# A change to a kernel

A Trainium2 kernel in Tile for eight cores. Each change is traced through the code before it is run; then its result is given, and at the end why.

## The inputs

From the reference program:

~~~python
kernel_name = 'mk_xattn_ffn_d1_seqx_r4_1bff6b'
~~~

The reference program's inputs, by name, type and shape, before any split over the cores:

~~~text
x: bfloat16 [4, 512, 512]
ctx_2048: bfloat16 [4, 512, 512]
L0_xattn_Wq: bfloat16 [512, 512]
L0_xattn_Wk: bfloat16 [512, 512]
L0_xattn_Wv: bfloat16 [512, 512]
L0_ffn_Wr: bfloat16 [512, 7]
L0_ffn_br: bfloat16 [7]
L0_ffn_gate_bias: bfloat16 [7]
L0_ffn_Wup: bfloat16 [7, 512, 512]
L0_ffn_bup: bfloat16 [7, 512]
L0_ffn_Wgate: bfloat16 [7, 512, 512]
L0_ffn_bgate: bfloat16 [7, 512]
L0_ffn_Wdown: bfloat16 [7, 512, 512]
L0_ffn_bdown: bfloat16 [7, 512]
L0_ffn_Wsu: bfloat16 [512, 512]
L0_ffn_bsu: bfloat16 [512]
L0_ffn_Wsg: bfloat16 [512, 512]
L0_ffn_bsg: bfloat16 [512]
L0_ffn_Wsd: bfloat16 [512, 512]
L0_ffn_bsd: bfloat16 [512]
~~~

## The kernel

This version passes the check below. Parts that the changes do not touch are left out, as marked.

~~~python
import contextlib
import ml_dtypes
import numpy as np
import concourse.bass as bass
import concourse.tile as tile
from concourse import mybir
from concourse.libnrt import PhysicalAddress, get_dma_mask_from_physical, logical_to_physical_core_id
BF = mybir.dt.bfloat16
F32 = mybir.dt.float32
AF = mybir.ActivationFunctionType
OP = mybir.AluOpType
AX = mybir.AxisListType
P = 128
NT = 2
NE = 7
IF_E = 2
FLAG_AT = 128.5
def input_shard_spec():
    return {
        "x": (("core_a", "core_b"), "hbm", None),
        "ctx_2048": (("core_a", "core_b"), None, None),
    }
def kernel(tc, ins, outs):
# ... lines 24 to 39 left out
    with es:
# ... lines 41 to 43 left out
        work = es.enter_context(tc.sbuf_pool(name="work", bufs=2))
# ... lines 45 to 51 left out
        def C(shape, dt, name):
            return cpool.tile(shape, dt, name=name)
# ... lines 54 to 58 left out
        ctxT = apool.tile([P, 4, 512], BF, name="ctxT")
        wkK = [apool.tile([P, 4, P], BF, name=f"wkK{i}") for i in range(4)]
        wV = [apool.tile([P, 4, 256], BF, name=f"wV{i}") for i in range(2)]
        wq = [apool.tile([P, 4, P], BF, name="wq0"), apool.tile([P, 4, 384], BF, name="wq1")]
# ... lines 63 to 73 left out
        for e in range(8):
            for lst, nm, snm in ((wu, "L0_ffn_Wup", "L0_ffn_Wsu"), (wg, "L0_ffn_Wgate", "L0_ffn_Wsg"), (wd, "L0_ffn_Wdown", "L0_ffn_Wsd")):
                t = wpool.tile([P, 4, 512], BF, name=f"{nm}{e}")
# ... lines 77 to 82 left out
        Vp = apool.tile([P, 4, 32, 17], BF, name="Vp")
# ... lines 84 to 88 left out
        def mtile(shape, dt, name):
            return psM.tile(shape, dt, name=name, tag="M")
        def warm(n, t=None):
            t = t if t is not None else mtile([P, 512], F32, "warm")
            while n > 0:
                c = min(n, 512)
                nc.tensor.matmul(t[:, 0:c], zer[:, 0:P], zer[:, 0:c], start=True, stop=True)
                n -= c
        Sb = [psS.tile([P, 2, 2, 256], F32, name=f"S{i}") for i in range(2)]
        pvb = [psP.tile([P, 512], F32, name=f"pv{i}") for i in range(2)]
        def bank(b):
            return Sb[b // 2][:, b % 2, :, :].rearrange("p a b -> p (a b)")
# ... lines 101 to 103 left out
        def build_selT():
            nc.vector.tensor_copy(selT[:].rearrange("p c (g i) -> p (c g) i", i=16), cst[0:48, 0:48].unsqueeze(2).to_broadcast([48, 48, 16]))
        st = work.tile([P, NT, 6], F32, name="lnst")
        mv = work.tile([P, NT, 2], F32, name="lnmv")
# ... lines 108 to 111 left out
        rs1 = work.tile([P, NT], F32, name="rs1")
# ... lines 113 to 125 left out
        gb = C([P, 2, NE], BF, "gb")
# ... lines 127 to 130 left out
        xnT = apool.tile([P, 4, 256], BF, name="xnT")
        xn = [awork.tile([P, 512], BF, name="xn", tag="xn") for _ in range(NT)]
        for t in range(NT):
            nc.vector.tensor_scalar(xn[t][:], xt[:, t, :], mv[:, t, 0:1], rs1[:, t:t + 1], op0=OP.subtract, op1=OP.mult)
        def xn_tr(t, eng):
            pt = mtile([P, 4, P], BF, "pt")
            for k in range(4):
                nc.tensor.transpose(pt[:, k, :], xn[t][:, k * P:(k + 1) * P], ident[:])
            eng(xnT[:, :, t * P:(t + 1) * P], pt[:])
        KT = [apool.tile([P, 512], BF, name=f"KT{j}") for j in range(4)]
        Qm = {}
        kr, qr, sk, sq, pks, psss, rsbs, prs = {}, {}, {}, {}, {}, {}, {}, {}
        def k_mm(j, k, dst=None):
            if k == 0:
                pks[j] = dst if dst is not None else mtile([P, 512], F32, "pk")[:]
            nc.tensor.matmul(pks[j], wkK[j][:, k, :], ctxT[:, k, :], start=(k == 0), stop=(k == 3))
        def k_ev(j, eng=None):
            kr[j] = awork.tile([P, 512], BF, name="kr", tag="kr", bufs=3)
            sk[j] = awork.tile([P, 512], BF, name="sk", tag="sk", bufs=2)
            (eng or nc.vector.tensor_copy)(kr[j][:], pks[j])
            (nc.gpsimd if j else nc.vector).tensor_tensor(sk[j][:], kr[j][:], kr[j][:], op=OP.mult)
        def q_mm(j, k, dst=None):
            if k == 0:
                pks[("q", j)] = dst if dst is not None else mtile([P, 256], F32, "pq")[:]
            lw = wq[0][:, k, :] if j == 0 else wq[1][:, k, (j - 1) * P:j * P]
            nc.tensor.matmul(pks[("q", j)], lw, xnT[:, k, :], start=(k == 0), stop=(k == 3))
        def q_ev(j, act=False):
            pq = pks[("q", j)]
            qr[j] = awork.tile([P, 256], BF, name="qr", tag="qr", bufs=3)
            sq[j] = awork.tile([P, 256], BF, name="sq", tag="sq", bufs=2)
            if act:
                nc.scalar.activation(sq[j][:], pq, AF.Square)
                nc.scalar.copy(qr[j][:], pq)
            else:
                nc.vector.tensor_copy(qr[j][:], pq)
                nc.vector.tensor_tensor(sq[j][:], qr[j][:], qr[j][:], op=OP.mult)
        def ssq_mm(j, c, dst=None):
            if c == 0:
                psss[j] = dst if dst is not None else mtile([P, P], F32, "pss")[:]
            src = sk[j][:, c * P:(c + 1) * P] if c < 4 else sq[j][:, (c - 4) * P:(c - 3) * P]
            nc.tensor.matmul(psss[j], selw[:, 40 - 8 * c:168 - 8 * c], src, start=(c == 0), stop=(c == 5))
        def rsq(j):
            rsbs[j] = awork.tile([48, P], BF, name="rsb", tag="rsb")
            rs = awork.tile([48, P], F32, name="rs", tag="rs", bufs=1)
            nc.scalar.activation(rs[:], psss[j][0:48, :], AF.Ln, bias=beps[0:48, 0:1])
            nc.scalar.activation(rsbs[j][:], rs[:], AF.Exp, scale=-0.5)
        def bcast(j, dst, c):
            nc.tensor.matmul(dst, selT[0:48, c, :], rsbs[j][:], start=True, stop=True)
        def scale_mm(j):
            b = prs[("b", j)] = mtile([P, 512], F32, "pra")
            for c in range(4):
                bcast(j, b[:, c * P:(c + 1) * P], c)
        def scale_mm2(j, dst=None):
            a = prs[j] = dst if dst is not None else mtile([P, 256], F32, "prb")[:]
            for c in (4, 5):
                bcast(j, a[:, (c - 4) * P:(c - 3) * P], c)
        def kt_ev(j, c0=0, c1_=512):
            nc.vector.tensor_tensor(KT[j][:, c0:c1_], kr[j][:, c0:c1_], prs[("b", j)][:, c0:c1_], op=OP.mult)
        def qm_ev(j, Ts, act=False):
            T0, T1 = Ts[0], Ts[-1] + 1
            if T0 == 0:
                Qm[j] = apool.tile([P, NT, 4, P], BF, name="Qm", tag="Qm", bufs=2)
            nc.vector.tensor_tensor(qr[j][:, T0 * P:T1 * P], qr[j][:, T0 * P:T1 * P], prs[j][:, T0 * P:T1 * P], op=OP.mult)
            for m in range(4):
                if act and m >= 2:
                    nc.scalar.activation(Qm[j][:, T0, m, :], qr[j][:, T0 * P:T1 * P], AF.Copy, scale=cst[:, 136 + m:137 + m])
                    continue
                nc.vector.tensor_scalar(Qm[j][:, T0:T1, m, :], qr[j][:, T0 * P:T1 * P].rearrange("p (t q) -> p t q", q=P), cst[:, 136 + m:137 + m], None, op0=OP.mult)
        pvhs = {}
        def v_mm(half, mt, k, dst=None):
            if k == 0:
                pvhs[(half, mt)] = dst if dst is not None else mtile([P, 256], F32, "pvh")
            nc.tensor.matmul(pvhs[(half, mt)][:, 0:256], ctxT[:, k, mt * P:(mt + 1) * P], wV[half][:, k, :], start=(k == 0), stop=(k == 3))
        def v_ev(half, mt, eng=None):
            (eng or nc.vector.tensor_copy)(Vp[:, mt, half * 16:half * 16 + 16, 0:16], pvhs[(half, mt)][:, 0:256].rearrange("p (h d) -> p h d", d=16))
        def u_k(j):
            return [(512, lambda k=k: k_mm(j, k)) for k in range(4)] + [(0, lambda: k_ev(j))]
        def u_q(j):
            return [(256, lambda k=k: q_mm(j, k)) for k in range(4)] + [(0, lambda: q_ev(j))]
        def u_v(half, mt):
            return [(256, lambda k=k: v_mm(half, mt, k)) for k in range(4)] + [(0, lambda: v_ev(half, mt))]
        def u_ssq(j):
            return [(128, lambda c=c: ssq_mm(j, c)) for c in range(6)] + [(0, lambda: deferred.append(lambda: rsq(j)))]
        def u_scale(j):
            return [(512, lambda: scale_mm(j)), (0, lambda: kt_ev(j)), (256, lambda: scale_mm2(j)), (0, lambda: qm_ev(j, (0, 1)))]
        x2 = C([P, NT, 512], F32, "x2")
        xh = [C([P, 512], BF, f"xh{t}") for t in range(NT)]
        x2T = [C([P, 4, P], BF, f"x2T{t}") for t in range(NT)]
        order = [(T, j) for j in range(4) for T in range(NT)]
        steps = [(T, j, mt) for (T, j) in order for mt in range(4)]
        pps, pvt = {}, {}
        def emit_S(i):
            T, j, mt = steps[i]
            for g in range(2):
                nc.tensor.matmul(Sb[i % 2][:, g, :, :].rearrange("p a b -> p (a b)"), KT[j][64 * g:64 * g + 64, mt * P:(mt + 1) * P],
                                 Qm[j][64 * g:64 * g + 64, T, :, :], start=True, stop=True)
        def emit_exp(i):
            pps[i] = awork.tile([P, 2, 4, P], BF, name="pp", tag="pp", bufs=3)
            nc.scalar.activation(pps[i][:].rearrange("p a b q -> p (a b q)"), Sb[i % 2][:].rearrange("p a b q -> p (a b q)"), AF.Exp, scale=0.25)
        def emit_PV(i):
            T, j, mt = steps[i]
            if (T, j // 2) not in pvt:
                pvt[(T, j // 2)] = pvb[T]
                nc.tensor.matmul(pvt[(T, j // 2)][:], zer[:, 0:P], zer[:], start=True, stop=False, skip_group_check=True)
            pv = pvt[(T, j // 2)]
            for g in range(2):
                for m in range(4):
                    h = 8 * j + 4 * g + m
                    nc.tensor.matmul(pv[:, (h % 16) * 17:(h % 16) * 17 + 17], pps[i][:, g, m, :], Vp[:, mt, h, :], start=False, stop=False, skip_group_check=True)
        st2 = [C([P, 4, 6], F32, f"st2_{t}") for t in range(NT)]
        xhl = [apool.tile([P, 2, 512], BF, name=f"xhl{t}") for t in range(NT)]
        nst = [0, 0]
        rza = C([P, NT, 32], F32, "rza")
        def post(T, c0, w):
            nh, h0 = w // 16, c0 // 16 % 16
            hs = slice(c0, c0 + w)
            pvv = pvb[T][:, h0 * 17:(h0 + nh) * 17].rearrange("p (h c) -> p h c", c=17)
            rz = rza[:, T, c0 // 16:c0 // 16 + nh]
            ns = nst[T]
            nst[T] += 1
            x2s, hi = x2[:, T, hs], xhl[T][:, 0, hs]
            return [
                lambda: nc.vector.reciprocal(rz, pvv[:, :, 16]),
                lambda: nc.vector.tensor_tensor(x2s.rearrange("p (h d) -> p h d", d=16), pvv[:, :, 0:16], rz.unsqueeze(2).to_broadcast([P, nh, 16]), op=OP.mult),
                lambda: nc.vector.tensor_tensor(x2s, x2s, xt[:, T, hs], op=OP.add),
                lambda: nc.vector.tensor_copy(hi, x2s),
                lambda: nc.vector.bn_stats(st2[T][:, ns, :], x2s),
                lambda: nc.vector.tensor_tensor(xhl[T][:, 1, hs], x2s, hi, op=OP.subtract),
            ]
        gx = {}
        def gate_tr(T, ks, eng):
            pt = mtile([P, 4, P], BF, "ptg")
            n_ = 2 * len(ks)
            for i, k in enumerate(ks):
                for hl in range(2):
                    nc.tensor.transpose(pt[:, 2 * i + hl, :], xhl[T][:, hl, k * P:(k + 1) * P], ident[:])
            g = work.tile([P, n_, P], BF, name="gx", tag=f"gx{n_}", bufs=4 if n_ == 2 else 2)
            for i, k in enumerate(ks):
                gx[(T, k)] = g[:, 2 * i:2 * i + 2, :]
            eng(g[:, 0:n_, :], pt[:, 0:n_, :])
        mv2, rs2, nmr, pgs, tgb = {}, {}, {}, {}, {}
        def ln2_stat(T):
            mv2[T] = work.tile([P, 2], F32, name="mv2", tag="mv2")
            nc.vector.bn_aggr(mv2[T][:], st2[T][:, 0:nst[T], :].rearrange("p a b -> p (a b)"))
        def ln2_rstd(T):
            rs2[T] = work.tile([P, 1], F32, name="rs2", tag="rs2")
            nc.scalar.activation(rs2[T][:], mv2[T][:, 1:2], AF.Ln, bias=beps[:, 1:2])
            nc.scalar.activation(rs2[T][:], rs2[T][:], AF.Exp, scale=-0.5)
        def ln2_nmr(T):
            nmr[T] = work.tile([P, 1], F32, name="nmr", tag="nmr")
            nc.vector.tensor_scalar(nmr[T][:], mv2[T][:, 0:1], rs2[T][:], -1.0, op0=OP.mult, op1=OP.mult)
        def ln2_apply(T):
            nc.scalar.activation(xh[T][:], x2[:, T, :], AF.Identity, scale=rs2[T][:], bias=nmr[T][:])
        def ln2_tr(T, eng):
            pt = mtile([P, 4, P], BF, "pt2")
            for k in range(4):
                nc.tensor.transpose(pt[:, k, :], xh[T][:, k * P:(k + 1) * P], ident[:])
            eng(x2T[T][:], pt[:])
        csum, gbs = C([P, NE], F32, "csum"), C([P, NE], F32, "gbs")
        def gate_off(T):
            tgb[T] = work.tile([P, 2, NE], F32, name="tgb", tag="tgb")
            nc.vector.scalar_tensor_tensor(tgb[T][:, 0, :], csum[:], nmr[T][:], gbs[:], op0=OP.mult, op1=OP.add)
            nc.vector.scalar_tensor_tensor(tgb[T][:, 1, :], csum[:], nmr[T][:], gb[:, 0, :], op0=OP.mult, op1=OP.add)
        def gate_mm(T, ks=(0, 1, 2, 3)):
            if 0 in ks:
                pgs[T] = mtile([P, 8], F32, "pg")
            for k in ks:
                for hl in range(2):
                    nc.tensor.matmul(pgs[T][:, 0:NE], gx[(T, k)][:, hl, :], wr[:, k, :], start=(k == 0 and hl == 0), stop=(k == 3 and hl == 1))
        mk, gmt, pen2, prob, gbt, m8t, posm, gt = {}, {}, {}, {}, {}, {}, {}, {}
        def top2(T):
            gbi = gbt[T] = work.tile([P, 8], F32, name="gbi", tag="gbi")
            nc.gpsimd.memset(gbi[:, 7:8], -3.0e38)
            nc.vector.scalar_tensor_tensor(gbi[:, 0:NE], pgs[T][:, 0:NE], rs2[T][:], tgb[T][:, 0, :], op0=OP.mult, op1=OP.add)
            m8 = m8t[T] = work.tile([P, 8], F32, name="m8", tag="m8")
            nc.vector.max(m8[:], gbi[:])
            mk[T] = C([P, NE], BF, f"mk{T}")
            nc.vector.tensor_scalar(mk[T][:], gbi[:, 0:NE], m8[:, 1:2], None, op0=OP.is_ge)
            pen2[T] = C([P, NE], F32, f"pen2_{T}")
            nc.vector.tensor_scalar(pen2[T][:], gbi[:, 0:NE], m8[:, 1:2], 1000.0, op0=OP.is_lt, op1=OP.mult)
            g = gt[T] = work.tile([P, 8], F32, name="g", tag="g")
            nc.vector.scalar_tensor_tensor(g[:, 0:NE], pgs[T][:, 0:NE], rs2[T][:], tgb[T][:, 1, :], op0=OP.mult, op1=OP.add)
        def top2b(T):
            pen = work.tile([P, 8], F32, name="pen", tag="pen")
            nc.vector.tensor_scalar(pen[:, 0:NE], gbt[T][:, 0:NE], m8t[T][:, 1:2], -1.0e30, op0=OP.is_lt, op1=OP.mult)
            gm = gmt[T] = work.tile([P, 8], F32, name="gm", tag="gm")
            nc.vector.tensor_tensor(gm[:, 0:NE], gt[T][:, 0:NE], pen[:, 0:NE], op=OP.add)
            nmx = work.tile([P, 1], F32, name="nmx", tag="nmx")
            nc.vector.tensor_reduce(nmx[:], gm[:, 0:NE], axis=AX.X, op=OP.max, negate=True)
            ex = gt[(T, "ex")] = work.tile([P, 8], F32, name="ex", tag="ex")
            se = gt[(T, "se")] = work.tile([P, 1], F32, name="se", tag="se")
            nc.scalar.activation(ex[:, 0:NE], gm[:, 0:NE], AF.Exp, bias=nmx[:], accum_out=se[:])
        def probs(T):
            rse = work.tile([P, 1], F32, name="rse", tag="rse")
            nc.vector.reciprocal(rse[:], gt[(T, "se")][:])
            prob[T] = C([P, 8], F32, f"prob{T}")
            nc.gpsimd.memset(prob[T][:, 7:8], 1.0)
            nc.vector.tensor_scalar(prob[T][:, 0:NE], gt[(T, "ex")][:, 0:NE], rse[:], None, op0=OP.mult)
        OH = [C([P, NE, P], BF, f"OH{t}") for t in range(NT)]
        LT, ones, iot = cst2[:, 0:128], cst2[:, 128:256], cst2[:, 256:384]
        bT = C([P, 4, 16], F32, "bT")
        def positions(T):
            pp_ = mtile([P, 8], F32, "ppos")
            nc.tensor.matmul(pp_[:, 0:NE], LT, mk[T][:], start=True, stop=(T == 0))
            if T == 1:
                nc.tensor.matmul(pp_[:, 0:NE], ones, mk[0][:], start=False, stop=True)
            posm[T] = C([P, NE], F32, f"posm{T}")
            nc.vector.tensor_tensor(posm[T][:], pp_[:, 0:NE], pen2[T][:], op=OP.add)
        def onehot(T, e, eng=None):
            (eng or nc.vector).tensor_scalar(OH[T][:, e - 1, :], iot, posm[T][:, e - 1:e], None, op0=OP.is_equal)
        def misc_consts():
            nc.vector.tensor_tensor(gbs[:], gb[:, 0, :], gb[:, 1, :], op=OP.add)
            pcs = mtile([P, 8], F32, "pcs")
            for k in range(4):
                nc.tensor.matmul(pcs[:, 0:NE], ones, wr[:, k, :], start=(k == 0), stop=(k == 3))
            nc.vector.tensor_copy(csum[:], pcs[:, 0:NE])
            ptb = mtile([P, 4, 16], BF, "ptb")
            for k in range(4):
                nc.tensor.transpose(ptb[:, k, :], brow[:, k * P:(k + 1) * P], ident[0:16, 0:16])
            nc.vector.tensor_copy(bT[:], ptb[:])
        pus, phs, uTs, hbs, gTs, ths, aas = {}, {}, {}, {}, {}, {}, {}
        def up_mm(e, key, rhs, alloc, its=(0, 1, 2, 3)):
            if 0 in its:
                pus[key] = alloc("pu")
            for it in its:
                for k in range(4):
                    nc.tensor.matmul(pus[key][:, it * P:(it + 1) * P], wu[e][:, k, it * P:(it + 1) * P], rhs[:, k, :], start=(k == 0), stop=(k == 3))
        def up_ev(e, key):
            uTs[key] = u = work.tile([P, 4, P], BF, name="uT", tag="uT", bufs=3)
            nc.vector.tensor_tensor(u[:], pus[key].rearrange("p (a b) -> p a b", b=P), bT[:, :, e:e + 1].to_broadcast([P, 4, P]), op=OP.add)
        def up_act(e, key):
            uTs[key] = u = work.tile([P, 4, P], BF, name="uT", tag="uT", bufs=3)
            for it in range(4):
                nc.scalar.activation(u[:, it, :], pus[key][:, it * P:(it + 1) * P], AF.Identity, bias=bT[:, it, e:e + 1])
        def gate_half(e, key, ih, alloc):
            u = uTs[key]
            phs[(key, ih)] = ph = alloc("ph")
            for i2 in range(2):
                it = 2 * ih + i2
                for k in range(4):
                    nc.tensor.matmul(ph[:, i2 * P:(i2 + 1) * P], wg[e][:, k, it * P:(it + 1) * P], u[:, k, :], start=(k == 0), stop=(k == 3))
        def gate_ev(e, key, ih):
            if ih == 0:
                hbs[key] = work.tile([P, 4, P], BF, name="hb", tag="hb", bufs=3)
            sl = slice(2 * ih, 2 * ih + 2)
            nc.vector.tensor_tensor(hbs[key][:, sl, :], phs[(key, ih)][:, 0:256].rearrange("p (a b) -> p a b", b=P),
                                    bT[:, sl, 8 + e:9 + e].to_broadcast([P, 2, P]), op=OP.add)
        def act_th(key, ih):
            if ih == 0:
                ths[key] = work.tile([P, 4, P], BF, name="th", tag="th")
            sl = slice(2 * ih, 2 * ih + 2)
            nc.scalar.activation(ths[key][:, sl, :], hbs[key][:, sl, :], AF.Tanh, scale=0.5)
        def act_a(key):
            aas[key] = work.tile([P, 4, P], BF, name="aa", tag="aa")
            nc.vector.tensor_tensor(aas[key][:], hbs[key][:], uTs[key][:], op=OP.mult)
        def act_g(key, ih):
            th = ths[key]
            if ih == 0:
                gTs[key] = C([P, 4, P], BF, f"gT{key}")
            sl = slice(2 * ih, 2 * ih + 2)
            nc.vector.tensor_scalar(th[:, sl, :], th[:, sl, :], 0.5, 0.5, op0=OP.mult, op1=OP.add)
            nc.vector.tensor_tensor(gTs[key][:, sl, :], aas[key][:, sl, :], th[:, sl, :], op=OP.mult)
        xss = {}
        def gather(e):
            pgx = mtile([P, 4, P], F32, "pgx")
            for k in range(4):
                for T in range(NT):
                    nc.tensor.matmul(pgx[:, k, :], xh[T][:, k * P:(k + 1) * P], OH[T][:, e - 1, :], start=(T == 0), stop=(T == 1))
            xss[e] = work.tile([P, 4, P], BF, name="xs", tag="xs")
            nc.scalar.copy(xss[e][:], pgx[:])
        def m_alloc(name):
            return mtile([P, 512], F32, name)[:]
        def guard():
            ok = work.tile([P, 64], F32, name="ok", tag="ok", bufs=1)
            bad = work.tile([P, 64], BF, name="bad", tag="bad", bufs=1)
            rzf = rza[:].rearrange("p t h -> p (t h)")
            nc.gpsimd.tensor_scalar(ok[:], rzf, 1.0e-9, None, op0=OP.is_ge)
            nc.gpsimd.tensor_scalar(bad[:], rzf, 1.0e6, None, op0=OP.is_le)
            nc.gpsimd.tensor_tensor(ok[:], ok[:], bad[:], op=OP.mult)
            nc.gpsimd.tensor_scalar(bad[:], ok[:], 0.5, 1000.0, op0=OP.is_lt, op1=OP.mult)
            return bad
        def guard_mm(bad):
            pf = pvb[1][0:1, :]
            nc.tensor.matmul(pf[:, 0:NE], ones[:, 0:1], mk[0][:], start=True, stop=False)
            nc.tensor.matmul(pf[:, 0:NE], ones[:, 0:1], mk[1][:], start=False, stop=True)
            nc.tensor.matmul(pf[:, NE:NE + 64], ones[:, 0:1], bad[:], start=True, stop=True)
            return pf
        def guard_flag(pf):
            mx = work.tile([1, 1], F32, name="fmx", tag="fmx", bufs=1)
            nc.vector.tensor_reduce(mx[:], pf[:, 0:NE + 64], axis=AX.X, op=OP.max)
            flag = C([1, 1], mybir.dt.int32, "flag")
            nc.vector.tensor_scalar(flag[:], mx[:], FLAG_AT, None, op0=OP.is_gt)
            return flag
        def slow_arm(neutral):
            for t_ in neutral:
                nc.gpsimd.memset(t_, 0.0)
            with tc.sbuf_pool(name="slow", bufs=1) as sp, tc.tile_pool(name="slowd", bufs=1, space=bass.MemoryType.DRAM) as dp:
                def T_(shape, dt, nm):
                    return sp.tile(shape, dt, name=nm, tag=nm)
                def tr(dst, src, n_=4):
                    pt = mtile([P, 4, P], BF, "spt")
                    for k in range(n_):
                        nc.tensor.transpose(pt[:, k, :], src(k), ident[:])
                    nc.scalar.copy(dst, pt[:, 0:n_, :])
                def rstd(v, eps, scale=1.0):
                    nc.scalar.activation(v, v, AF.Ln, bias=eps, scale=scale)
                    nc.scalar.activation(v, v, AF.Exp, scale=-0.5)
                def layernorm(dst, src):
                    a, m = T_([P, 6], F32, "la"), T_([P, 2], F32, "lm")
                    nc.vector.bn_stats(a[:], src)
                    nc.vector.bn_aggr(m[:], a[:])
                    rstd(m[:, 1:2], beps[:, 1:2])
                    nc.vector.tensor_scalar(dst, src, m[:, 0:1], m[:, 1:2], op0=OP.subtract, op1=OP.mult)
                def proj(lhs, rhs):
                    ps = mtile([P, 512], F32, "sproj")
                    for k in range(4):
                        nc.tensor.matmul(ps[:], lhs(k), rhs(k), start=(k == 0), stop=(k == 3))
                    return ps[:]
                rd = dp.tile([18 * P, 512], BF, name="rd")
                ws = dp.tile([3, 8, 512, 512], BF, name="ws")
# ... lines 451 to 463 left out
                KQ = T_([P, 4, 768], BF, "KQ")
                KQf = KQ[:].rearrange("p j c -> p (j c)")
                V = T_([P, 6, 512], BF, "V")
# ... lines 467 to 487 left out
                with tc.For_i(0, 64, 1, hint_engines=()) as i:
# ... lines 489 to 506 left out
                    nc.vector.reciprocal(nm[:, 1:2], nm[:, 1:2])
                    nc.vector.scalar_tensor_tensor(x2f[:, bass.ds(i * 16, 16)], po[:], nm[:, 1:2], xtf[:, bass.ds(i * 16, 16)], op0=OP.mult, op1=OP.add)
                with tc.For_i(0, NT, 1, hint_engines=()) as T:
                    res = T_([P, 512], F32, "sq_")
# ... lines 511 to 515 left out
                    tr(hT[0][:], lambda k: hb[:, k * P:(k + 1) * P])
                    nc.vector.tensor_tensor(f[:], f[:], hb[:], op=OP.subtract)
                    hl = T_([P, 512], BF, "xb2")
                    nc.scalar.copy(hl[:], f[:])
                    tr(hT[1][:], lambda k: hl[:, k * P:(k + 1) * P])
                    pg = mtile([P, 8], F32, "spg")
                    for i in range(2):
                        for k in range(4):
                            nc.tensor.matmul(pg[:, 0:NE], hT[i][:, k, :], wr[:, k, :], start=(i == 0 and k == 0), stop=(i == 1 and k == 3))
                    lg, bi, m8 = (T_([P, 8], F32, nm_) for nm_ in ("s_lg", "s_bi", "s_m8"))
                    pr, z = T_([P, 9], F32, "s_pr"), T_([P, 2], F32, "nm")
                    nc.gpsimd.memset(bi[:], -3.0e38)
                    nc.gpsimd.memset(pr[:], 1.0)
                    nc.vector.tensor_tensor(lg[:, 0:NE], pg[:, 0:NE], gb[:, 0, :], op=OP.add)
                    nc.vector.tensor_tensor(bi[:, 0:NE], lg[:, 0:NE], gb[:, 1, :], op=OP.add)
                    nc.vector.max(m8[:], bi[:])
                    nc.vector.tensor_scalar(bi[:, 0:NE], bi[:, 0:NE], m8[:, 1:2], -1.0e30, op0=OP.is_lt, op1=OP.mult)
                    nc.vector.tensor_tensor(lg[:, 0:NE], lg[:, 0:NE], bi[:, 0:NE], op=OP.add)
                    nc.vector.tensor_reduce(z[:, 0:1], lg[:, 0:NE], axis=AX.X, op=OP.max, negate=True)
                    nc.scalar.activation(pr[:, 1:8], lg[:, 0:NE], AF.Exp, bias=z[:, 0:1], accum_out=z[:, 1:2])
                    nc.vector.reciprocal(z[:, 1:2], z[:, 1:2])
                    nc.vector.tensor_scalar(pr[:, 1:8], pr[:, 1:8], z[:, 1:2], None, op0=OP.mult)
                    pb = T_([P, 8], BF, "s_pb")
                    nc.scalar.copy(pb[:], pr[:, 1:9])
                    ppt = mtile([8, P], BF, "s_ppt")
                    nc.tensor.transpose(ppt[:], pb[:], ident[:])
                    pbT = T_([8, P], BF, "s_pbT")
                    nc.scalar.copy(pbT[:], ppt[:])
                    po = mtile([P, 512], F32, "s_po")
                    nc.tensor.matmul(po[:], pbT[:], bd[:], start=True, stop=True)
                    nc.vector.tensor_tensor(res[:], res[:], po[:], op=OP.add)
                    with tc.For_i(0, 8, 1, hint_engines=()) as e:
                        w_ = dT[:].rearrange("p k c -> p (k c)")[:, 0:12 * 512].rearrange("p (a c) -> p a c", c=512)
                        for k in range(3):
                            nc.sync.dma_start(out=w_[:, 4 * k:4 * k + 4, :], in_=ws[k, bass.ds(e, 1)].rearrange("o (t p) i -> p (o t) i", p=P))
                        bb = T_([P, 4, 2], F32, "bb")
                        nc.gpsimd.tensor_copy(bb[:, :, 0:1], bT[:, :, bass.ds(e, 1)])
                        nc.gpsimd.tensor_copy(bb[:, :, 1:2], bT[:, :, bass.ds(e + 8, 1)])
                        pe = T_([P, 1], F32, "pe")
                        nc.gpsimd.tensor_copy(pe[:], pr[:, bass.ds(e, 1)])
                        u, h2, th = (T_([P, 4, P], BF, nm_) for nm_ in ("s_u", "s_hb", "s_th"))
                        def dense(dst, src, k0, b):
                            t1 = T_([P, 512], BF, "xb")
                            nc.scalar.copy(t1[:], proj(lambda k: src[:, k, :], lambda k: w_[:, k0 + k, :]))
                            pt = mtile([P, 4, P], BF, "spt")
                            for k in range(4):
                                nc.tensor.transpose(pt[:, k, :], t1[:, k * P:(k + 1) * P], ident[:])
                            nc.vector.tensor_tensor(dst[:], pt[:], bb[:, :, b:b + 1].to_broadcast([P, 4, P]), op=OP.add)
                        dense(u, hT[0], 0, 0)
                        dense(h2, u, 4, 1)
                        nc.scalar.activation(th[:], h2[:], AF.Tanh, scale=0.5)
                        nc.vector.tensor_scalar(th[:], th[:], 0.5, 0.5, op0=OP.mult, op1=OP.add)
                        nc.vector.tensor_tensor(h2[:], h2[:], u[:], op=OP.mult)
                        nc.vector.tensor_tensor(h2[:], h2[:], th[:], op=OP.mult)
                        nc.vector.scalar_tensor_tensor(res[:], proj(lambda k: h2[:, k, :], lambda k: w_[:, 8 + k, :]), pe[:], res[:], op0=OP.mult, op1=OP.add)
                    nc.vector.tensor_copy(x2f[:, bass.ds(T * 512, 512)], res[:])
                nc.tensor.matmul(accs[0], zer[:, 0:P], zer[:, 0:256], start=True, stop=False, skip_group_check=True)
        xn_tr(0, nc.scalar.copy)
        nc.vector.tensor_scalar(selw[:, 40:48], cst[:, P:P + 8], 1.0 / 16, None, op0=OP.mult)
        build_selT()
# ... lines 576 to 579 left out
        for k in range(4):
            q_mm(0, k, bank(1)[:, 0:256])
        q_ev(0, act=True)
        warm(512, pvb[1])
        for c in range(6):
            ssq_mm(0, c, bank(2)[:, 0:P])
# ... lines 586 to 589 left out
        scale_mm(0)
        qm_ev(0, (0,), act=True)
        kt_ev(0, 0, 128)
        kt_ev(0, 128, 512)
        for k in range(4):
            v_mm(0, 0, k, pvb[1])
        qm_ev(0, (1,))
        k_ev(1, nc.scalar.copy)
        v_ev(0, 0)
        emit_S(0)
        for k in range(4):
            v_mm(0, 1, k, pvb[0])
        v_ev(0, 1)
        def tr_item(T, ks):
            return [(256 * len(ks), lambda: gate_tr(T, ks, nc.vector.tensor_copy))]
        cur = [0]
        def wpv(n_):
            while n_ > 0:
                c = min(n_, 240)
                nc.tensor.matmul(pvb[cur[0]][:, 272:272 + c], zer[:, 0:P], zer[:, 0:c], start=False, stop=False, skip_group_check=True)
                n_ -= c
        def W(n_):
            return [(n_, lambda: wpv(n_))]
        queue = u_v(0, 2) + u_q(1) + u_v(0, 3) + u_ssq(1) + W(256) + u_scale(1) + W(256) + u_q(2)
        queue += u_k(2) + u_v(1, 0) + u_ssq(2) + u_v(1, 1) + u_scale(2) + u_v(1, 2) + u_v(1, 3) + u_k(3) + u_q(3)
        queue += u_ssq(3) + tr_item(0, (0, 1)) + tr_item(1, (0, 1)) + u_scale(3)
        posts = {12: (0, 0, 256), 16: (1, 0, 256), 20: (0, 256, 128), 24: (1, 256, 128)}
        late = {
            24: [lambda: gate_tr(0, (2,), nc.vector.tensor_copy), lambda: wpv(256)],
            25: [lambda: wpv(256), misc_consts],
            26: [lambda: wpv(480)],
            27: [lambda: gate_tr(1, (2,), nc.vector.tensor_copy), lambda: wpv(256)],
            28: [lambda: wpv(480)] + post(0, 384, 128) + [lambda: ln2_stat(0)],
            29: [lambda: gate_tr(0, (3,), nc.vector.tensor_copy), lambda: wpv(256)],
            30: [lambda: gate_mm(0), lambda: wpv(480)],
            31: [lambda: ln2_rstd(0), lambda: ln2_nmr(0), lambda: ln2_apply(0), lambda: wpv(480)],
        }
        n = len(steps)
        deferred = []
        bg = []
        done = 0
        for i in range(n):
            emit_exp(i)
            while deferred:
                deferred.pop(0)()
            if i + 1 < n:
                emit_S(i + 1)
            if i >= 1:
                emit_PV(i - 1)
            cur[0] = steps[max(i - 1, 0)][0]
            if i in late:
                assert not queue
                for f in late[i]:
                    f()
            else:
                target = 1024 * (i + 1) if i < 6 else 6144 + 870 * (i - 5)
                cur[0] = steps[max(i - 1, 0)][0]
                while queue and (done < target - 100 or queue[0][0] == 0):
                    c, f = queue.pop(0)
                    f()
                    done += c
                if done < target - 200:
                    wpv(target - done)
                    done = target
            if i in posts:
                bg.extend(post(*posts[i]))
            for _ in range(3):
                if bg:
                    bg.pop(0)()
        emit_PV(n - 1)
        psS_cm.__exit__(None, None, None)
        psE = es.enter_context(tc.psum_pool(name="psE", bufs=1))
        banks = [psE.tile([P, 512], F32, name=f"bk{i}") for i in range(4)]
        for f in post(1, 384, 128):
            f()
        ln2_stat(1)
        warm(512, banks[3])
        ln2_tr(0, nc.scalar.copy)
        ln2_rstd(1)
        gate_tr(1, (3,), nc.vector.tensor_copy)
        ln2_nmr(1)
        up_mm(0, "s0", x2T[0], lambda name: banks[0][:])
        gate_off(1)
        ln2_apply(1)
        gate_mm(1)
        nc.scalar.preload_act_table_set("exp_and_others")
        gate_off(0)
        top2(0)
        top2(1)
        positions(0)
        positions(1)
        onehot(0, 1)
        onehot(1, 1)
        up_ev(0, "s0")
        gather(1)
        ln2_tr(1, nc.scalar.copy)
        gate_half(0, "s0", 0, lambda name: banks[1][:])
        top2b(0)
        gate_half(0, "s0", 1, lambda name: banks[2][:])
        gate_ev(0, "s0", 0)
        gate_ev(0, "s0", 1)
        probs(0)
        top2b(1)
        onehot(0, 2)
        onehot(1, 2)
        for t in range(NT):
            onehot(t, 3, nc.gpsimd)
        ea.close()
        pieces = [(0, 0), (0, 256), (1, 0), (1, 256)]
        accs = [pvb[0][:, 0:256], banks[1][:, 0:256], banks[2][:, 0:256], banks[3][:, 0:256]]
        def acc_mm(piece, lhsT, rhs, start=False):
            nc.tensor.matmul(accs[piece], lhsT, rhs, start=start, stop=False, skip_group_check=True)
        def down_shared(piece):
            T, c0 = pieces[piece]
            for k in range(4):
                acc_mm(piece, gTs[f"s{T}"][:, k, :], wd[0][:, k, c0:c0 + 256], start=(k == 0))
        pTb = {}
        pbs = {}
        def bias_pb(T):
            pbs[T] = work.tile([P, 8], BF, name="pb", tag="pb")
            nc.gpsimd.tensor_copy(pbs[T][:], prob[T][:])
        def bias_prep(T):
            pb = pbs[T]
            ppt = mtile([8, P], BF, "ppt")
            nc.tensor.transpose(ppt[:], pb[:], ident[:])
            pTb[T] = C([8, P], BF, f"pTb{T}")
            nc.scalar.copy(pTb[T][:], ppt[:])
        def bias_out(piece):
            T, c0 = pieces[piece]
            acc_mm(piece, pTb[T][:], bd[:, c0:c0 + 256])
        OHw, pTe, ys = {}, {}, {}
        def comb_w(e):
            for T in range(NT):
                OHw[(T, e)] = w = work.tile([P, P], BF, name="ohw", tag="ohw", bufs=4)
                nc.gpsimd.tensor_scalar(w[:], iot, posm[T][:, e - 1:e], prob[T][:, e - 1:e], op0=OP.is_equal, op1=OP.mult)
        def comb_t(e):
            pt = mtile([P, 2, P], BF, "ptc")
            for T in range(NT):
                nc.tensor.transpose(pt[:, T, :], OHw[(T, e)][:], ident[:])
            pTe[e] = C([P, 2, P], BF, f"pTe{e}")
            nc.scalar.copy(pTe[e][:], pt[:])
        ypool = es.enter_context(tc.sbuf_pool(name="ypool", bufs=1))
        def down(e, half=None):
            py = pvb[1]
            if e not in ys:
                ys[e] = ypool.tile([P, 512], BF, name=f"y{e}")
            cs = slice(0, 512) if half is None else slice(256 * half, 256 * half + 256)
            for k in range(4):
                nc.tensor.matmul(py[:, cs], gTs[e][:, k, :], wd[e][:, k, cs], start=(k == 0), stop=(k == 3))
            nc.scalar.copy(ys[e][:, cs], py[:, cs])
        def combine(e, piece):
            T, c0 = pieces[piece]
            acc_mm(piece, pTe[e][:, T, :], ys[e][:, c0:c0 + 256])
        def U(name):
            return banks[0][:]
        H = (lambda name: banks[1][:], lambda name: banks[2][:])
        badt = guard()
        act_a("s0")
        act_th("s0", 0)
        act_th("s0", 1)
        up_mm(0, "s1", x2T[1], lambda name: banks[3][:])
        act_g("s0", 0)
        act_g("s0", 1)
        up_ev(0, "s1")
        probs(1)
        pflag = guard_mm(badt)
        for e in range(1, 8):
            up_mm(e, e, xss[e], U)
            up_ev(e, e)
            if e < 7:
                gather(e + 1)
            if e == IF_E:
                flag = nc.values_load(flag_t[0:1, 0:1], min_val=0, max_val=1)
                with tc.If(flag > 0, preferred_fallthrough_block=False):
                    slow_arm([uTs[e][:], xss[e + 1][:], xh[0][:], xh[1][:], prob[0][:], prob[1][:]] + [g_[:] for g_ in gTs.values()]
                             + [y_[:] for y_ in ys.values()] + [p_[:] for p_ in pTe.values()])
            if e == 1:
                down_shared(0)
                for ih in range(2):
                    gate_half(0, "s1", ih, H[ih])
                    gate_ev(0, "s1", ih)
                    act_th("s1", ih)
# ... lines 772 to 777 left out
            if e < 5:
                for t in range(NT):
                    onehot(t, e + 3, nc.gpsimd)
            comb_w(e)
            for ih in range(2):
                gate_half(e, e, ih, H[ih])
                gate_ev(e, e, ih)
                act_th(e, ih)
# ... lines 786 to 799 left out
        ob = [opool.tile([P, 256], BF, name=f"ob{i}") for i in range(4)]
        every = [opool.tile([P, 7, 256], BF, name=f"every{i}") for i in range(4)]
        def finish_piece(i):
            T, c0 = pieces[i]
            nc.vector.tensor_tensor(ob[i][:], accs[i], x2[:, T, c0:c0 + 256], op=OP.add)
        for i in range(1, 4):
# ... lines 806 to 839 left out
~~~

## The check

Each version is built for the chip and then run in the instruction-level simulator with its race detector on. The run must end, and the outputs must be finite and agree with the reference within bounds. A version can fail by a data race, a semaphore race, a deadlock, NaN or inf, wrong values, a read of memory that it has not written, or a refusal by the build. The simulator fills memory that was never written with NaN and refuses most reads of bytes that still belong to an earlier tile. Tile gives a tile its slot at its first write; tiles of one tag take their slots in the order in which the code first writes them, while other ready work may be reordered; a deadlock over slots is found when the kernel is built.

## Change 1, to the kernel above

~~~diff
--- before.py
+++ after.py
@@ -241,7 +241,7 @@
         xhl = [apool.tile([P, 2, 512], BF, name=f"xhl{t}") for t in range(NT)]
         nst = [0, 0]
         rza = C([P, NT, 32], F32, "rza")
-        def post(T, c0, w):
+        def post(T, c0, w, hi_eng=None):
             nh, h0 = w // 16, c0 // 16 % 16
             hs = slice(c0, c0 + w)
             pvv = pvb[T][:, h0 * 17:(h0 + nh) * 17].rearrange("p (h c) -> p h c", c=17)
@@ -253,7 +253,7 @@
                 lambda: nc.vector.reciprocal(rz, pvv[:, :, 16]),
                 lambda: nc.vector.tensor_tensor(x2s.rearrange("p (h d) -> p h d", d=16), pvv[:, :, 0:16], rz.unsqueeze(2).to_broadcast([P, nh, 16]), op=OP.mult),
                 lambda: nc.vector.tensor_tensor(x2s, x2s, xt[:, T, hs], op=OP.add),
-                lambda: nc.vector.tensor_copy(hi, x2s),
+                lambda: (hi_eng or nc.vector.tensor_copy)(hi, x2s),
                 lambda: nc.vector.bn_stats(st2[T][:, ns, :], x2s),
                 lambda: nc.vector.tensor_tensor(xhl[T][:, 1, hs], x2s, hi, op=OP.subtract),
             ]
@@ -276,21 +276,27 @@
             rs2[T] = work.tile([P, 1], F32, name="rs2", tag="rs2")
             nc.scalar.activation(rs2[T][:], mv2[T][:, 1:2], AF.Ln, bias=beps[:, 1:2])
             nc.scalar.activation(rs2[T][:], rs2[T][:], AF.Exp, scale=-0.5)
-        def ln2_nmr(T):
+        def ln2_nmr(T, eng=None):
             nmr[T] = work.tile([P, 1], F32, name="nmr", tag="nmr")
-            nc.vector.tensor_scalar(nmr[T][:], mv2[T][:, 0:1], rs2[T][:], -1.0, op0=OP.mult, op1=OP.mult)
+            (eng or nc.vector).tensor_scalar(nmr[T][:], mv2[T][:, 0:1], rs2[T][:], -1.0, op0=OP.mult, op1=OP.mult)
         def ln2_apply(T):
             nc.scalar.activation(xh[T][:], x2[:, T, :], AF.Identity, scale=rs2[T][:], bias=nmr[T][:])
+        def ln2_apply_v(T):
+            nc.vector.tensor_scalar(xh[T][:], x2[:, T, :], mv2[T][:, 0:1], rs2[T][:], op0=OP.subtract, op1=OP.mult)
         def ln2_tr(T, eng):
             pt = mtile([P, 4, P], BF, "pt2")
             for k in range(4):
                 nc.tensor.transpose(pt[:, k, :], xh[T][:, k * P:(k + 1) * P], ident[:])
             eng(x2T[T][:], pt[:])
         csum, gbs = C([P, NE], F32, "csum"), C([P, NE], F32, "gbs")
-        def gate_off(T):
-            tgb[T] = work.tile([P, 2, NE], F32, name="tgb", tag="tgb")
-            nc.vector.scalar_tensor_tensor(tgb[T][:, 0, :], csum[:], nmr[T][:], gbs[:], op0=OP.mult, op1=OP.add)
-            nc.vector.scalar_tensor_tensor(tgb[T][:, 1, :], csum[:], nmr[T][:], gb[:, 0, :], op0=OP.mult, op1=OP.add)
+        def gate_off(T, i, eng):
+            if i == 0:
+                tgb[T] = work.tile([P, 2, NE], F32, name="tgb", tag="tgb")
+            if eng is nc.gpsimd:
+                eng.tensor_scalar(tgb[T][:, i, :], csum[:], nmr[T][:], None, op0=OP.mult)
+                eng.tensor_tensor(tgb[T][:, i, :], tgb[T][:, i, :], (gbs, gb[:, 0])[i][:], op=OP.add)
+                return
+            eng.scalar_tensor_tensor(tgb[T][:, i, :], csum[:], nmr[T][:], (gbs, gb[:, 0])[i][:], op0=OP.mult, op1=OP.add)
         def gate_mm(T, ks=(0, 1, 2, 3)):
             if 0 in ks:
                 pgs[T] = mtile([P, 8], F32, "pg")
@@ -329,13 +335,15 @@
         OH = [C([P, NE, P], BF, f"OH{t}") for t in range(NT)]
         LT, ones, iot = cst2[:, 0:128], cst2[:, 128:256], cst2[:, 256:384]
         bT = C([P, 4, 16], F32, "bT")
-        def positions(T):
-            pp_ = mtile([P, 8], F32, "ppos")
-            nc.tensor.matmul(pp_[:, 0:NE], LT, mk[T][:], start=True, stop=(T == 0))
+        ppos = {}
+        def positions_mm(T):
+            pp_ = ppos[T] = mtile([P, 8], F32, "ppos")
             if T == 1:
-                nc.tensor.matmul(pp_[:, 0:NE], ones, mk[0][:], start=False, stop=True)
+                nc.tensor.matmul(pp_[:, 0:NE], ones, mk[0][:], start=True, stop=False)
+            nc.tensor.matmul(pp_[:, 0:NE], LT, mk[T][:], start=(T == 0), stop=True)
+        def positions_ev(T):
             posm[T] = C([P, NE], F32, f"posm{T}")
-            nc.vector.tensor_tensor(posm[T][:], pp_[:, 0:NE], pen2[T][:], op=OP.add)
+            nc.vector.tensor_tensor(posm[T][:], ppos[T][:, 0:NE], pen2[T][:], op=OP.add)
         def onehot(T, e, eng=None):
             (eng or nc.vector).tensor_scalar(OH[T][:, e - 1, :], iot, posm[T][:, e - 1:e], None, op0=OP.is_equal)
         def misc_consts():
@@ -614,15 +622,17 @@
         queue += u_k(2) + u_v(1, 0) + u_ssq(2) + u_v(1, 1) + u_scale(2) + u_v(1, 2) + u_v(1, 3) + u_k(3) + u_q(3)
         queue += u_ssq(3) + tr_item(0, (0, 1)) + tr_item(1, (0, 1)) + u_scale(3)
         posts = {12: (0, 0, 256), 16: (1, 0, 256), 20: (0, 256, 128), 24: (1, 256, 128)}
+        p0 = post(0, 384, 128)
         late = {
             24: [lambda: gate_tr(0, (2,), nc.vector.tensor_copy), lambda: wpv(256)],
             25: [lambda: wpv(256), misc_consts],
             26: [lambda: wpv(480)],
             27: [lambda: gate_tr(1, (2,), nc.vector.tensor_copy), lambda: wpv(256)],
-            28: [lambda: wpv(480)] + post(0, 384, 128) + [lambda: ln2_stat(0)],
-            29: [lambda: gate_tr(0, (3,), nc.vector.tensor_copy), lambda: wpv(256)],
-            30: [lambda: gate_mm(0), lambda: wpv(480)],
-            31: [lambda: ln2_rstd(0), lambda: ln2_nmr(0), lambda: ln2_apply(0), lambda: wpv(480)],
+            28: [lambda: wpv(480)] + [p0[i] for i in (0, 1, 2, 4)] + [lambda: ln2_stat(0), p0[3], p0[5]],
+            29: [lambda: wpv(480)],
+            30: [lambda: ln2_rstd(0), lambda: wpv(240), lambda: gate_tr(0, (3,), nc.vector.tensor_copy), lambda: ln2_nmr(0, nc.gpsimd),
+                 lambda: gate_off(0, 0, nc.gpsimd), lambda: gate_off(0, 1, nc.gpsimd), lambda: ln2_apply_v(0)],
+            31: [lambda: gate_mm(0), lambda: wpv(480), lambda: ln2_tr(0, nc.scalar.copy), lambda: top2(0), lambda: wpv(240)],
         }
         n = len(steps)
         deferred = []
@@ -660,37 +670,39 @@
         psS_cm.__exit__(None, None, None)
         psE = es.enter_context(tc.psum_pool(name="psE", bufs=1))
         banks = [psE.tile([P, 512], F32, name=f"bk{i}") for i in range(4)]
-        for f in post(1, 384, 128):
-            f()
+        p1 = post(1, 384, 128, nc.scalar.copy)
+        positions_mm(0)
+        for i in (0, 1, 2, 3, 4):
+            p1[i]()
         ln2_stat(1)
-        warm(512, banks[3])
-        ln2_tr(0, nc.scalar.copy)
         ln2_rstd(1)
+        p1[5]()
+        warm(256, banks[3])
+        up_mm(0, "s0", x2T[0], lambda name: banks[0][:])
+        positions_ev(0)
         gate_tr(1, (3,), nc.vector.tensor_copy)
+        up_act(0, "s0")
         ln2_nmr(1)
-        up_mm(0, "s0", x2T[0], lambda name: banks[0][:])
-        gate_off(1)
+        gate_off(1, 0, nc.vector)
+        gate_mm(1)
+        gate_off(1, 1, nc.vector)
         ln2_apply(1)
-        gate_mm(1)
         nc.scalar.preload_act_table_set("exp_and_others")
-        gate_off(0)
-        top2(0)
+        gate_half(0, "s0", 0, lambda name: banks[1][:])
         top2(1)
-        positions(0)
-        positions(1)
-        onehot(0, 1)
+        positions_mm(1)
+        positions_ev(1)
+        gate_half(0, "s0", 1, lambda name: banks[2][:])
+        onehot(0, 1, nc.gpsimd)
         onehot(1, 1)
-        up_ev(0, "s0")
+        onehot(0, 2, nc.gpsimd)
         gather(1)
         ln2_tr(1, nc.scalar.copy)
-        gate_half(0, "s0", 0, lambda name: banks[1][:])
         top2b(0)
-        gate_half(0, "s0", 1, lambda name: banks[2][:])
         gate_ev(0, "s0", 0)
         gate_ev(0, "s0", 1)
         probs(0)
         top2b(1)
-        onehot(0, 2)
         onehot(1, 2)
         for t in range(NT):
             onehot(t, 3, nc.gpsimd)
~~~

### Trace

1. Hunks in diff order.
 - `post` gains `hi_eng`; it touches the write of `xhl[T][:, 0, hs]`.
 - `ln2_nmr` gains `eng`. `ln2_apply_v` is new and writes `xh[T]` from `x2`, `mv2`, `rs2`.
 - `gate_off(T, i, eng)` writes one row of `tgb[T]` [P,2,7]; on GpSimd it uses two instructions.
 - `positions` splits into `positions_mm` (tag M, `ppos`) and `positions_ev` (`posm`), with the T=1 matmuls swapped.
 - `late` 28 to 31: `p0` is reordered; `gate_tr(0,(3,))` moves to 30; `gate_mm(0)`, `ln2_tr(0)`, `top2(0)` land in 31.
 - Tail: `p1` uses a ScalarE copy, `up_act` replaces `up_ev` for s0, `gate_half` comes earlier, and three one-hots change place or engine.

2. `post`. `ns = nst[T]` is taken when `post` is called. `p0 = post(0, 384, 128)` runs before the loop, so it gets ns=0; the calls at i=12 and i=20 get 1 and 2. The old call sat in the `late` dictionary, which was also evaluated before the loop, so the numbering is the same. At 28, `ln2_stat(0)` reads `st2[0][:, 0:3, :]`. Slots 1 and 2 were written from `bg`, three items a trip, finished by i=21; slot 0 comes from `p0[4]`, placed before `ln2_stat(0)`. All three are written.

3. Is `hi` written before the readers under the new order? At 28 the list is 0, 1, 2, 4, stat, 3, 5. `p0[5]` subtracts `hi` after `p0[3]` writes it. The transposes of columns 384:512 are in `gate_tr(0, (3,), ...)` at 30. For T=1, `p1[3]` is `nc.scalar.copy(hi, x2s)`, and `p1[5]` on VectorE follows in program order after `ln2_rstd(1)`. This is now a cross-engine dependency, and Tile records it as a read after write. `gate_tr(1, (3,), ...)` comes after `p1[5]`. Closed.

4. Are the PV sums complete? Steps 24 to 27 are T=0, j=3; `emit_PV(27)` is emitted at i=28 ahead of the `late` items. `emit_PV(31)` is emitted after the loop and before `p1`. The `wpv` fillers write zeros with `start=False` at columns 272 and up, past the 16*17=272 used, so `wpv(240)` ends at 512, the bank end. Sums are untouched.

5. GpSimd path at 30: `ln2_rstd(0)` on ScalarE writes `rs2[0]`; `ln2_nmr(0, nc.gpsimd)` reads `mv2[0]` and `rs2[0]`, all SBUF fp32. `gate_off(0, 0, ...)` allocates `tgb[0]`, writes `csum*nmr` into row 0, then adds `gbs[:]` in place. Row 1 adds `gb[:, 0][:]`, shape [P,7], bf16. `csum` and `gbs` come from `misc_consts` at 25. No operand is in PSUM, which the Trainium skill's PSUM page forbids to GpSimd. Each core reads only its own partitions, and Tile supplies the waits. The arithmetic equals the old fused form up to rounding.

6. Does `eng is nc.gpsimd` choose the right branch? Both sides name the same attribute of `nc`; if it is one stored object, the two-instruction branch is taken. How the builder stores it is not printed. If the test were false, `scalar_tensor_tensor` would go to GpSimd, whose legality the Trainium skill does not settle. A residual doubt only.

7. `ln2_apply_v(0)`: `x2 - mean`, times rstd, with two [P,1] scalars both fp32, satisfying the Vector page's shared-dtype rule. The result equals `rstd*x + nmr`. `x2[:, 0, :]` is complete after `p0[2]`. `xh[0]` is next read by `ln2_tr(0)` at 31.

8. `late` 31: `gate_mm(0)` needs `gx[(0,k)]`: k=0,1 from the queue, which must be empty by `assert not queue`; k=2 from 24; k=3 from 30. The tag `gx2` has four slots and four tiles: (0,2), (1,2), (0,3), (1,3). `top2(0)` reads `pgs[0]`, `rs2[0]` and both `tgb[0]` rows, all written at 30 and 31. It fits.

9. Could tag M deadlock? The psM line is left out, but Sb takes four banks and pv two, so at most two M slots exist in that phase. First writes now run: ptg(0,3), pg(0), pt2(0), ppos(0), ptg(1,3), pg(1), ppos(1), pgx(1), pt2(1). With two slots: pg(0) in A, pt2(0) in B. ppos(0) waits for `top2(0)` to release pg(0) or for the copy to release pt2(0); its data need `mk[0]` from `top2(0)` anyway. ptg(1,3) waits for pt2's ScalarE copy or for `positions_ev(0)`, which precedes it in code. pg(1) needs ptg's VectorE copy or `positions_ev(0)`. No freeing instruction sits behind the write that awaits it.

10. Engine queues at the turn of the loop. TensorE: `emit_PV(31)`, ppos(0), warm, s0 up, ptg(1,3). VectorE: `top2(0)`, p1 items, `positions_ev(0)`, ptg copy, nmr(1). ScalarE: x2T[0] copy, `p1[3]`, rstd(1), `up_act`. ppos(0) waits on VectorE's `top2(0)`, which waits on `gate_mm(0)`, earlier on TensorE. `p1[0]` waits on `emit_PV(31)`, also earlier. `up_act` waits on the up matmuls, which wait on the x2T copy ahead of it on ScalarE. All edges point backwards.

11. `positions_mm(1)`: the ones matmul has start=True, stop=False, then `LT` with `start=(T == 0)`, False at T=1, stop=True. For T=0 the sole matmul has start and stop True. Sums are equal to before. `posm[0]` is written by `positions_ev(0)` ahead of `onehot(0, 1, nc.gpsimd)`, and `pen2[0]` by `top2(0)`.

12. Banks. `warm(256, banks[3])` covers 0:256; the rest of `banks[3]` is written by the s1 up projection before any printed read. `up_act` reads `banks[0]` in four 128-column slices, all written by `up_mm`, with a fp32 [P,1] bias from `bT` (written at 25), and writes every `it` of `u`. `gate_half` into `banks[1]` and `banks[2]` follows `up_act`; each half is read by `gate_ev` before either becomes an accumulator.

13. One-hots: (0,1), (0,2) on GpSimd, (1,1), (1,2) on VectorE, then e=3 for both. `gather(1)` reads (0,1) and (1,1), emitted before it; (1,2) precedes `gather(2)` inside the e loop. `iot` and `posm` are SBUF. `xh[1]` comes from `ln2_apply(1)` before `gather(1)`. `slow_arm` is partly left out; its printed names are still written.

14. `top2b(0)` now comes after `top2(1)`: tags `gbi`, `m8`, `g`, `tgb`, `rs2`, `nmr`, `mv2` have two slots and exactly two tiles in the printed lines, so T=0 values survive.

15. Weighing: no fault was met on any schedule. The riskiest new access is `ppos[0]`, held in tag M across the tail start; `positions_ev(0)` before `gate_tr(1, (3,), ...)` closes it. The engine identity test is the remaining unknown. The forecast is that the version passes.

Verdict before the run: it passes the check (chance of passing: 88 in 100).

### Result

The version passed the check.

## Why change 1 passed

A near version was refused by the build:

~~~text
ValueError: I-984: Engine Pool is invalid for TensorScalarPtr instruction. Must be DVE. A scalar_tensor_tensor runs only on the Vector engine (DVE), and the compiler refuses the program. Use nc.vector.scalar_tensor_tensor
~~~

From that version to this one:

~~~diff
--- before.py
+++ after.py
@@ -293,4 +293,8 @@
             if i == 0:
                 tgb[T] = work.tile([P, 2, NE], F32, name="tgb", tag="tgb")
+            if eng is nc.gpsimd:
+                eng.tensor_scalar(tgb[T][:, i, :], csum[:], nmr[T][:], None, op0=OP.mult)
+                eng.tensor_tensor(tgb[T][:, i, :], tgb[T][:, i, :], (gbs, gb[:, 0])[i][:], op=OP.add)
+                return
             eng.scalar_tensor_tensor(tgb[T][:, i, :], csum[:], nmr[T][:], (gbs, gb[:, 0])[i][:], op0=OP.mult, op1=OP.add)
         def gate_mm(T, ks=(0, 1, 2, 3)):
~~~

The place most likely to break is the move of `gate_off(0, 0, nc.gpsimd)` and `gate_off(0, 1, nc.gpsimd)` onto the Pool engine. The rule comes from the message: a `scalar_tensor_tensor` "runs only on the Vector engine (DVE)". In the near version both calls lead to `eng.scalar_tensor_tensor(tgb[T][:, i, :], csum[:], nmr[T][:], ...)` with `eng` as Pool, and the build stopped with "Engine Pool is invalid for TensorScalarPtr instruction".

The lines that differ, `if eng is nc.gpsimd:` up to `return`, split the work into `tensor_scalar` by `nmr[T][:]` and an in-place `tensor_tensor` add. The product plus `gbs` or `gb[:, 0]` is the same formula, and all operands are in SBUF. Had the identity test been false, the same refused instruction would have been issued; the pass shows the branch was taken. T=1 passes `nc.vector` and keeps the fused form.

The remaining reorderings keep each producer ahead of its reader: `p0[3]` before `p0[5]`, `p0[5]` before `gate_tr(0, (3,), ...)`, and `positions_ev(0)` before the one-hots. In `positions_mm(1)` only the first matmul starts the group. A chip run was not run.

The trace in hindsight. Steps 5 and 6 decided it: step 5 found the two Pool instructions, and step 6 named the instruction that would be at risk if the branch were missed. The pass and the near version's message settle both of step 6's doubts: the identity test holds, and the fused form on Pool is refused.

Step 13's "its printed names are still written" cannot be checked for `pTe` and `ys`, whose entries are created in `comb_t` and `down` and whose calls are left out; the printed arm only clears the entries that exist. Step 9's two M slots are inferred, since the `psM` line is left out, and step 12's `banks[3]` claim covers printed reads only. Step 1 miscounts the one-hots: only (0,1) and (0,2) change, since the lines of (1,1) and (1,2) stand unchanged in the diff. Step 14's "now" is false: `top2b(0)` already came after `top2(1)` before the change.

To carry over. When a Vector instruction is moved to GpSimd through an engine argument, check that each instruction form is legal on Pool: `scalar_tensor_tensor` is not, while the `tensor_scalar` and `tensor_tensor` pair passed the build here.
